# A change to a kernel

A Trainium2 kernel in raw Bass. Each change is traced through the code before it is run; then its result is given, and at the end why.

## The inputs

From the reference program:

~~~python
kernel_name = 'mk_seq_postln_d1_jaxref_r8_5dfa99'
~~~

The reference program's inputs, by name, type and shape:

~~~text
L0_attn_x: float32 [4, 1024, 128]
L0_attn_Wq: float32 [128, 128]
L0_attn_bq: float32 [128]
L0_attn_Wk: float32 [128, 128]
L0_attn_bk: float32 [128]
L0_attn_Wv: float32 [128, 128]
L0_attn_bv: float32 [128]
L0_attn_Wo: float32 [128, 128]
L0_attn_bo: float32 [128]
L0_ffn_router_prob: float32 [4, 256, 4]
L0_ffn_norm_w: float32 [128]
L0_ffn_norm_b: float32 [128]
L0_ffn_q_w: float32 [128, 128]
L0_ffn_q_b: float32 [128]
L0_ffn_k_w: float32 [128, 128]
L0_ffn_k_b: float32 [128]
L0_ffn_v_w: float32 [128, 128]
L0_ffn_v_b: float32 [128]
L0_ffn_o_w: float32 [128, 128]
L0_ffn_o_b: float32 [128]
~~~

## The kernel

This version passes the check below. Parts that the changes do not touch are left out, as marked.

~~~python
from contextlib import ExitStack
import concourse.bass as bass
from concourse import mybir
ALU = mybir.AluOpType
ACT = mybir.ActivationFunctionType
AX_X = mybir.AxisListType.X
F32 = mybir.dt.float32
BF16 = mybir.dt.bfloat16
I32 = mybir.dt.int32
P = 128
B = 4
T = 1024
D = 128
TT = T // P
EPS = 1e-5
H1 = 16
HD1 = D // H1
TOP = T // 5
HALF = TOP // 2
PAIRS = H1 // 2
H2 = 8
HD2 = D // H2
SEG = 4
K_SLOTS = (0, 1, 0, 1, 2, 0)
Q_SLOTS = (0, 0, 1, 1, 0, 2)
SLOTS = len(K_SLOTS)
ROWS = 16 * SLOTS
GUARD = 2
KR = ROWS + GUARD
VW = 32
QTS = 4
RING = 4
M_BANKS = 3
AHEAD = 2
SHIFTS = tuple(range(28, 0, -3)) + (0,)
ROUNDS = len(SHIFTS)
class Layer:
    def __init__(self, index):
        self.one = index == 1
        self.units = PAIRS if self.one else 2 * H2
        self.u0 = 0 if self.one else PAIRS
        self.qw = HALF if self.one else P
        self.nq = QTS * self.qw
        self.scale = HD1 ** -0.5 if self.one else D ** -0.5
        self.hd = HD1 if self.one else HD2
    def slot(self, u):
        return (u if self.one else u // 2) % RING
    def q0(self, u):
        return 0 if self.one else u % 2 * self.nq
L1, L2 = Layer(1), Layer(2)
BANK_STEPS = {"q", "k", "v", "norm", "round", "position", "at", "y", "xt", "q2", "k2", "v2", "ft", "fo"}
PREPARE = ([(1, "q", 0), (2, "q", 1), (3, "squares", 0), (3, "k", 0), (4, "k", 1), (4, "norm", 0), (5, "norm", 1)]
           + [(s, "round", r) for r, s in enumerate((6, 7, 8, 9, 10, 12, 13, 14, 16, 17, 18))]
           + [(19, "positions", 0), (20, "positions", 1), (21, "positions", 2), (21, "positions", 3)]
           + [(19, "v", 0), (20, "v", 1), (22, "position", 0)]
           + [(21 + s // 2, "spread", s) for s in range(SLOTS)])
BETWEEN_1 = [(2, "at", 0), (3, "at", 1), (4, "y", 0), (5, "y", 1), (6, "norm1", 0), (9, "norm2", 0), (12, "norm3", 0),
             (13, "xt", 0), (14, "xt", 1), (15, "q2", 0), (16, "q2", 1), (17, "k2", 0), (18, "k2", 1),
             (19, "v2", 0), (20, "v2", 1)]
BETWEEN_2 = [(2, "at", 0), (3, "at", 1), (4, "y", 0), (5, "y", 1), (6, "norm1", 0), (8, "norm2", 0), (10, "norm3", 0),
             (11, "xt", 0), (12, "xt", 1), (13, "q2", 0), (14, "q2", 1), (15, "k2", 0), (16, "k2", 1),
             (21, "v2", 0), (22, "v2", 1)]
FINISH = [(7, "ft", 0), (8, "ft", 1), (9, "fo", 0), (10, "fo", 1), (11, "norm4", 0), (14, "norm5", 0)]
SEL_VECTOR, SEL_VECTOR_ALONE = 6, 12
VECTOR_STEPS = {"first": 57, "loop1": 110, "last1": 58, "head2": 66, "loop2": 67, "last2": 62, "end": 1}
class Segment:
    def __init__(self, name, before, times, layer=None, after=None, prepare=False, between=False, finish=False):
        self.name, self.layer, self.next_layer = name, layer, after
        self.prepare, self.between, self.finish = prepare, between, finish
        self.units = n = layer.units if layer else 0
        self.slot_kt = (1, 4, 6, 7) if layer is L1 else (1, 5)
        self.slots = len(self.slot_kt)
        self.steps = {}
        for on, todo in ((prepare, PREPARE), (between, BETWEEN_1 if layer is L1 else BETWEEN_2), (finish, FINISH)):
            for slot, step, i in todo if on else ():
                self.steps.setdefault(slot, []).append((step, i))
        order = []
        if layer is None:
            order += [x for slot in sorted(self.steps) for x in self.steps[slot]]
            order += [("gather", 0), ("gather", 1), ("guard", 0)] if after else []
        for u in range(n):
            at = [self.steps.get(u * self.slots + j, []) for j in range(self.slots)]
            guard = [("guard", u + 1)] if self.has(u + 1) else []
            turn = [("turn", u - 1)] if u else []
            if layer.one:
                if u + AHEAD < n or after is L1:
                    order += [("gather", u + AHEAD)]
                order += at[0] + turn + guard + at[1] + ([("scatter", u - 1)] if u else []) + at[2] + at[3]
            else:
                order += at[0] + guard + turn + at[1]
        if layer:
            order += [("turn", n - 1)] + ([("scatter", n - 1)] if layer.one else [])
        uses = [x for x in order if x[0] in ("gather", "guard", "turn", "scatter")]
        self.index = {key: i for i, key in enumerate(uses)}
        steps = [x for x in order if x[0] in BANK_STEPS]
        self.step_index = {key: i for i, key in enumerate(steps)}
        self.uses, self.step_uses, self.times = len(uses), len(steps), times
        self.before_x, self.before_y = before
        self.after = self.before_x + times * len(uses), self.before_y + times * len(steps)
    def has(self, u):
        return u < self.units or self.next_layer is not None
    def layer_of(self, u):
        return self.layer if u < self.units else self.next_layer
    def unit(self, u):
        if u < self.units:
            return self.layer, self.batch, u
        if self.next_layer is self.layer:
            return self.layer, self.batch + 1, u - self.units
        return self.next_layer, 0, u - self.units
    def loads(self, u):
        n = self.units
        if self.layer.one:
            if u + 3 < n or self.next_layer is L1:
                return [u + 3]
            return [n + 2 * (u - 6)] if u >= 6 else []
        return [u + 4] if u % 2 == 0 and self.has(u + 4) else []
    def x0(self):
        return self.it * self.uses + self.before_x
    def at(self, it, batch, other=None, done=None):
        self.it, self.batch, self.other, self.done = it, batch, other, done
        return self
    def x(self, *key):
        return self.it * self.uses + (self.before_x + self.index[key])
    def y(self, *key):
        return self.it * self.step_uses + (self.before_y + self.step_index[key])
# ... lines 126 to 133 left out
    out, before = [], (0, 0)
    for name, times, what in plan:
        out.append(Segment(name, before, times, **what))
        before = out[-1].after
    return out
def run(engine, body):
    first, loop1, last1, head2, loop2, last2, end = segments()
    body(first.at(0, None, 0))
    with engine.Fori(0, B - 1) as i:
        body(loop1.at(i, i, i + 1))
    body(last1.at(0, B - 1, 0))
    body(head2.at(0, 0, 1))
    with engine.Fori(0, B - 2) as i:
        body(loop2.at(i, i + 1, i + 2, i))
    body(last2.at(0, B - 1, None, B - 2))
    body(end.at(0, None, None, B - 1))
def build(nc, t_in, out):
    ctx = ExitStack()
    with ctx:
        def sb(name, shape, dt=F32):
            return ctx.enter_context(nc.sbuf_tensor(name, shape, dt))
        def ps(name, shape, dt=F32):
            return ctx.enter_context(nc.psum_tensor(name, shape, dt))
        def sem(name):
            return ctx.enter_context(nc.semaphore(name))
        def dram(name, shape, dt):
            return nc.dram_tensor(name, shape, dt, kind="Internal").ap()
# ... lines 161 to 213 left out
        mv = sb("mv", [P, TT, 2])
        var = sb("var", [P, TT])
        rstd = sb("rstd", [P, TT])
        eps_t = sb("eps_t", [P, TT])
        power = sb("power", [P, TT])
        keys = sb("keys", [KR, RING, T], BF16)
        queries = sb("queries", [KR, RING, T], BF16)
        values = sb("values", [P, RING, TT * 2 * VW])
        sel = sb("sel", [P, 2, 2, TT, TOP], BF16)
        sel_t = sb("sel_t", [HALF, 2, 2, 2, T], BF16)
        pos_b = sb("pos_b", [HALF, 2, 2, T], BF16)
        probs = sb("probs", [P, RING, 512])
        mx2 = sb("mx_halves", [P, 2, QTS, 2])
        mx = sb("mx", [P, QTS])
        mx_rest = sb("mx_rest", [P, QTS])
        g_part = sb("g_part", [P, 2, GUARD, QTS], BF16)
        g_row = sb("g_row", [GUARD * QTS, RING, P], BF16)
        pv_sb = sb("pv_sb", [P, 2, P])
        den = sb("den", [P, QTS])
        o_sel = sb("o_sel", [HALF, QTS, HD1])
        o_rest = sb("o_rest", [HALF, QTS, HD1])
        o_part = sb("o_part", [HALF, 2, QTS, 3, HD1], BF16)
        mbank = [ps(f"mbank{i}", [P, 512]) for i in range(M_BANKS)]
        sbank = [ps(f"sbank{i}", [P, 512]) for i in range(2)]
        vbank = ps("vbank", [P, 512])
        xbank = ps("xbank", [P, 512])
        ybank = ps("ybank", [P, 512])
        xbank_b, ybank_b = xbank[:, :].bitcast(BF16), ybank[:, :].bitcast(BF16)
        w_in, w_zero = sem("weights_loaded"), sem("weights_zeroed")
        c_pool, c_vec, c_rdy = sem("constants_pool"), sem("constants_vector"), sem("constants_ready")
        xT_in, mid_in, fin_in_s = sem("xT_loaded"), sem("between_loaded"), sem("finish_loaded")
        n2_rdy, cnt_rdy, pos_rdy = sem("norms_ready"), sem("count_ready"), sem("positions_ready")
        pos_out = sem("positions_stored")
        qp_rdy, kp_rdy, qs_rdy = sem("q_parts_ready"), sem("k_parts_ready"), sem("q_slots_ready")
        k1_out, qk2_out = sem("k1_parts_stored"), sem("second_parts_stored")
        p_step, v_step = sem("pool_step"), sem("vector_step")
        kv_in = [sem(f"unit_loaded{i}") for i in range(RING)]
        pb_in = [sem(f"position_rows_loaded{i}") for i in range(2)]
        sel_v, sel_p, selt_v = sem("sel_vector"), sem("sel_pool"), sem("sel_t_ready")
        max_mm, max_red = sem("max_scores"), sem("max_reduced")
        gp_rdy, on_rdy = sem("guard_parts"), sem("outputs_normed")
        x_mm, x_read = sem("unit_bank_written"), sem("unit_bank_read")
        y_mm, y_read = sem("step_bank_written"), sem("step_bank_read")
        guard_in = [sem(f"guard_rows_loaded{i}") for i in range(RING)]
        score_mm, exp_done, pv_mm, pv_ev = sem("scores"), sem("exponentials"), sem("values_added"), sem("values_copied")
        att_out, p_var = sem("attention_stored"), sem("variance_eps")
        x1_rdy, x1_out, xh_rdy = sem("x1_ready"), sem("x1_stored"), sem("x_hat_ready")
        sd_rdy, rt_rdy = sem("variance_ready"), sem("deviation_ready")
        y_rdy, y_out = sem("output_ready"), sem("output_stored")
        p_hold, v_hold, s_hold = sem("pool_hold"), sem("vector_hold"), sem("dma_hold")
        FREE_S, FREE_M, FREE_P, FREE_V, FREE_A = 2, 2, RING, 1, 16
        def unit_no(b, L, u):
            return b * 8 + u if L.one else b * 16 + (B * 8 + u)
        def tile_no(b, L, u, kt):
            return b * (8 * TT) + (u * TT + kt) if L.one else b * (16 * TT) + ((B * 8 + u) * TT + kt)
        def half_no(b, L, u, q, c):
            h = 2 * q + c
            return b * (8 * 2 * QTS) + (u * 2 * QTS + h) if L.one else \
                b * (16 * 2 * QTS) + ((B * 8 + u) * 2 * QTS + h)
        def kv_count(b, L, u):
            return b * 64 + 32 * (u // RING + 1) if L.one else b * 96 + (B * 64 + 48 * (u // 2 // RING + 1))
        def guard_count(b, L, u):
            return b * 64 + 32 * (u // RING + 1) if L.one else b * 128 + (B * 64 + 32 * (u // RING + 1))
        def att_stored(b, L):
            return b * 16 + (FREE_A if L.one else 16 * B + FREE_A)
        def norm_no(seg, which):
            first = {"last1": 0, "head2": 2, "loop2": 4, "last2": 2 * B, "end": 2 * B + 1}[seg.name]
            if seg.name == "loop2":
                return seg.it * 3 + (first + which)
            if seg.name in ("last2", "end"):
                return first + (B - 2)
            return first + which
        def dve_tiles(seg):
            return SEL_VECTOR_ALONE if seg.layer is None else SEL_VECTOR
        def slot_read(engine, seg, u):
            if u >= 3 and ("gather", u - 2) not in seg.index:
                engine.wait_ge(x_mm, seg.x0())
            elif u >= 2 or seg.units:
                engine.wait_ge(x_mm, seg.x("gather", u - 2) + 1)
        block = ctx.enter_context(nc.Block())
        @block.sync
        def _(sp):
# ... lines 296 to 300 left out
            for i, name in enumerate(("bk", "q_b", "k_b", "norm_w", "norm_b")):
                sp.dma_start(cols[:, i:i + 1], t_in[name]).then_inc(w_in, 16)
            sp.sem_inc(att_out, FREE_A)
            sp.wait_ge(w_zero, 2)
            for e in range(SEG):
# ... lines 306 to 308 left out
            def one(dram, b):
                return dram[bass.ds(b, 1)]
            def heads16(dram, b, g):
                return one(dram, b)[:, 16 * g:16 * g + 16].rearrange("b r s t -> (b r s) t")
            def tokens(dram, b):
                return one(dram, b).rearrange("b (a p) d -> (b p) a d", p=P)
            def held(sem_, value):
                sp.wait_ge(sem_, value)
                sp.sem_inc(s_hold, 1)
            def load_unit(L, b, u):
                s, g = L.slot(u), u if L.one else u // 2
                if L.one:
                    sp.dma_start(keys[0:ROWS, s, :], heads16(k1_dram, b, g)).then_inc(kv_in[s], 16)
                    sp.dma_start(values[:, s, :], v1_all[:, g].rearrange("p a b c -> p (a b c)")).then_inc(kv_in[s], 16)
                else:
                    sp.dma_start(keys[0:ROWS, s, :], heads16(k2_dram, b, g)).then_inc(kv_in[s], 16)
                    sp.dma_start(values[:, s, 0:TT * VW], v2_all[:, g].rearrange("p a b -> p (a b)")).then_inc(kv_in[s], 16)
                    sp.dma_start(queries[0:ROWS, s, :], heads16(q2_dram, b, g)).then_inc(kv_in[s], 16)
            def load_positions(b, u):
                sp.dma_start(pos_b[:, u % 2], one(pos_dram, b)[:, 2 * u:2 * u + 2].broadcast_to([HALF, 2, T]))\
                  .then_inc(pb_in[u % 2], 16)
            def guard_rows(seg, u):
                sp.wait_ge(x_read, seg.x("guard", u) + 1)
                L, b, v = seg.unit(u)
                s, q0 = L.slot(v), L.q0(v)
                for g in range(GUARD):
                    sp.dma_start(queries[ROWS + g:ROWS + g + 1, s, q0:q0 + L.nq].rearrange("p (a b) -> p a b", a=QTS),
                                 g_row[QTS * g:QTS * g + QTS, v % RING, 0:L.qw]).then_inc(guard_in[v % RING], 16)
            def units(seg):
                L, b = seg.layer, seg.batch
                for step in UNIT_DMAS.get((seg.name, "start"), ()):
# ... lines 340 to 360 left out
            def load_xT(seg):
                sp.dma_start(xT[:, :], one(t_in["xT"], seg.other).rearrange("b d t -> (b d) t")).then_inc(xT_in, 16)
            def store_k1(seg):
                held(kp_rdy, seg.other + 1)
                for s in range(SLOTS):
                    sp.dma_start(one(k1_dram, seg.other)[:, :, s].rearrange("b d t -> (b d) t"),
                                 k_part[K_SLOTS[s]][:, :]).then_inc(k1_out, 16)
            def store_positions(seg):
                held(pos_rdy, seg.other + 1)
                sp.dma_start(one(pos_dram, seg.other).rearrange("b h t -> (b h) t"), pos_row[0:P:8, :]).then_inc(pos_out, 16)
            def prepared(seg):
                held(k1_out, seg.other * 96 + 96)
                held(y_read, seg.y("v", 1) + 1)
            def load_between(seg):
                held(att_out, att_stored(seg.other, L1) + 16)
                for dst, src in ((x_tok[:, :, :], tokens(t_in["x"], seg.other)),
                                 (att_in[:, :, :].rearrange("p t d -> p (t d)"),
                                  one(att1_dram, seg.other).rearrange("b p n -> (b p) n"))):
                    sp.dma_start(dst, src).then_inc(mid_in, 16)
            def store_x1(seg):
                held(x1_rdy, seg.other + 1)
                sp.dma_start(one(x1_dram, seg.other).rearrange("b p n -> (b p) n"),
                             x1[:, :, :].rearrange("p t d -> p (t d)")).then_inc(x1_out, 16)
            def store_q2(seg):
                held(qp_rdy, seg.other + (B + 1))
                for s in range(SLOTS):
                    sp.dma_start(one(q2_dram, seg.other)[:, :, s].rearrange("b d t -> (b d) t"),
                                 q_part[Q_SLOTS[s]][:, :]).then_inc(qk2_out, 16)
            def store_k2(seg):
                held(kp_rdy, seg.other + (B + 1))
                for s in range(SLOTS):
                    sp.dma_start(one(k2_dram, seg.other)[:, :, s].rearrange("b d t -> (b d) t"),
                                 k_part[K_SLOTS[s]][:, :]).then_inc(qk2_out, 16)
            def projected(seg):
                held(qk2_out, seg.other * 192 + 192)
                held(x1_out, seg.other * 16 + 16)
                held(y_read, seg.y("v2", 1) + 1)
            def load_finish(seg):
                held(att_out, att_stored(seg.done, L2) + 16)
                for dst, src in ((fin_in, att2_dram), (x1_in, x1_dram)):
                    sp.dma_start(dst[:, :, :].rearrange("p t d -> p (t d)"),
                                 one(src, seg.done).rearrange("b p n -> (b p) n")).then_inc(fin_in_s, 16)
            def store_output(seg):
                held(y_rdy, seg.done + 1)
                sp.dma_start(tokens(out, seg.done), y_sb[:, :, :]).then_inc(y_out, 16)
            def output_stored(seg):
                held(y_out, seg.done * 16 + 16)
            UNIT_DMAS = {("loop1", "start"): (load_xT,), ("last1", "start"): (load_between,),
# ... lines 409 to 435 left out
            sp.wait_ge(y_out, B * 16)
            sp.wait_ge(att_out, 2 * B * 16 + FREE_A)
        @block.gpsimd
        def _(pool):
# ... lines 440 to 453 left out
            def split(no, src, part, rdy):
                n = no * 3
                pool.tensor_tensor(part[0][:, :], src[:, :], ones_t[:, :], ALU.mult).then_inc(p_step, 1)
                pool.wait_ge(p_step, n + 1)
                pool.tensor_tensor(rest[:, :], src[:, :], part[0][:, :], ALU.subtract).then_inc(p_step, 1)
                pool.wait_ge(p_step, n + 2)
                pool.tensor_tensor(part[1][:, :], rest[:, :], ones_t[:, :], ALU.mult).then_inc(p_step, 1)
                pool.wait_ge(p_step, n + 3)
                pool.tensor_tensor(part[2][:, :], rest[:, :], part[1][:, :], ALU.subtract).then_inc(rdy, 1)
            def split_q(seg):
                pool.wait_ge(y_read, seg.y("q", 1) + 1)
                split(seg.other * 2, q32, q_part, qp_rdy)
            def split_k(seg):
                pool.wait_ge(y_read, seg.y("k", 1) + 1)
                pool.wait_ge(qp_rdy, seg.other + 1)
                split(seg.other * 2 + 1, k32, k_part, kp_rdy)
            def split_q2(seg):
                pool.wait_ge(y_read, seg.y("q2", 1) + 1)
                split(seg.other * 2 + 2 * B, q32, q_part, qp_rdy)
            def split_k2(seg):
                pool.wait_ge(y_read, seg.y("k2", 1) + 1)
                pool.wait_ge(qp_rdy, seg.other + (B + 1))
                split(seg.other * 2 + (2 * B + 1), k32, k_part, kp_rdy)
            def sel_tiles(seg, u):
                n, v = seg.units, seg.unit(u)[2]
                if seg.prepare and u >= n:
                    pool.wait_ge(y_read, seg.y("position", 0) + 1)
                slot_read(pool, seg, u)
                pool.sem_inc(p_hold, 1)
                for i in range(dve_tiles(seg), 16):
                    h, t = i // TT, i % TT
                    ins = pool.tensor_scalar(sel[:, v % 2, h, t, :], iota_u[:, :], pos_col[:, t, 2 * v + h:2 * v + h + 1],
                                             None, ALU.is_equal)
                ins.then_inc(sel_p, 1)
            def deviations(no):
                pool.wait_ge(sd_rdy, no + 1)
                pool.tensor_tensor(var[:, :], mv[:, :, 1], eps_t[:, :], ALU.add).then_inc(p_var, 1)
                pool.wait_ge(p_var, no + 1)
                pool.tensor_tensor(rstd[:, :], var[:, :], power[:, :], ALU.pow).then_inc(rt_rdy, 1)
            def body(seg):
                if seg.name == "first":
                    split_q(seg)
                    split_k(seg)
                    for u in range(3):
                        sel_tiles(seg, u)
                elif seg.layer is L1:
                    for u in range(L1.units):
                        if seg.prepare and u == 1:
                            split_q(seg)
                        if seg.prepare and u == 2:
                            split_k(seg)
                        if seg.between and u in (1, 2):
                            deviations(norm_no(seg, u - 1))
                        if seg.layer_of(u + 3) is L1:
                            sel_tiles(seg, u + 3)
                    if seg.between:
# ... lines 510 to 521 left out
        @block.scalar
        def _(act):
            def exps(seg, u, kt):
                L, n = seg.layer, tile_no(seg.batch, seg.layer, u, kt)
                act.wait_ge(score_mm, n + 1)
                act.wait_ge(pv_mm, n + (1 - RING + FREE_P))
                act.activation(probs[:, kt % RING, 0:L.nq], sbank[kt % 2][:, 0:L.nq], ACT.Exp,
                               scale=L.scale).then_inc(exp_done, 1)
            def copy_queries(seg, u):
                act.wait_ge(x_mm, seg.x("gather", u) + 1)
                v = seg.unit(u)[2]
                act.activation(queries[0:ROWS, v % RING, 0:L1.nq], xbank[0:ROWS, 0:L1.nq], ACT.Copy).then_inc(x_read, 1)
            def copy_values(seg, u):
                L = seg.layer
                act.wait_ge(pv_mm, tile_no(seg.batch, L, u, TT - 1) + (1 + FREE_P))
                act.activation(pv_sb[:, u % 2, 0:L.qw], vbank[:, 0:L.qw], ACT.Copy).then_inc(pv_ev, 1)
            def halves(dst, i):
                return dst[:, 512 * i:512 * i + 512]
            def step(seg, name, i):
                if name == "spread":
                    if i == 0:
                        act.wait_ge(qp_rdy, seg.other + 1)
                    to = q_slots[:, :, :, :].rearrange("p t (g h) (x d s) -> p (t g) h x d s", h=2, x=2, s=SLOTS)
                    frm = q_part[Q_SLOTS[i]][:, :].rearrange("p (a h d) -> p a h d", h=2, d=HD1)
                    for h in range(2):
                        act.activation(to[:, :, h, h, :, i], frm[:, :, h, :], ACT.Copy).then_inc(qs_rdy, 1)
                if name not in ("q", "k", "v", "norm", "at", "xt", "q2", "k2", "v2", "ft"):
                    return
                act.wait_ge(y_mm, seg.y(name, i) + 1)
                if name == "q":
                    ins = act.activation(halves(q32, i), ybank[:, :], ACT.Copy)
                elif name == "k":
                    ins = act.activation(halves(k32, i), ybank[:, :], ACT.Identity, bias=cols[:, 0:1])
                elif name == "v":
                    if seg.layer is not None and i == 0:
                        act.wait_ge(kv_in[3], kv_count(seg.batch, L1, 7))
                        act.wait_ge(kv_in[2], kv_count(seg.batch, L1, 6))
                        act.wait_ge(kv_in[1], kv_count(seg.batch, L1, 5))
                        act.wait_ge(kv_in[0], kv_count(seg.batch, L1, 4))
                    frm = ybank[:, :].rearrange("p (t g h d) -> p g t h d", g=PAIRS, h=2, d=HD1)
                    act.activation(v1_all[:, :, 4 * i:4 * i + 4, 0, 0:HD1], frm[:, :, :, 0, :], ACT.Copy)
                    ins = act.activation(v1_all[:, :, 4 * i:4 * i + 4, 1, 0:HD1], frm[:, :, :, 1, :], ACT.Copy)
                elif name == "norm":
                    ins = act.activation(halves(norms, i), ybank[:, :], ACT.Copy)
                elif name == "at":
                    ins = act.activation(halves(tr, i), ybank[:, :], ACT.Copy)
                elif name == "xt":
                    ins = act.activation(halves(tr, i), ybank[:, :], ACT.Identity, bias=cols[:, 4:5], scale=cols[:, 3:4])
# ... lines 570 to 573 left out
                elif name == "v2":
                    if seg.layer is L2 and i == 0:
                        for s in range(RING):
                            act.wait_ge(kv_in[s], kv_count(seg.batch, L2, 8 + 2 * s))
                    ins = act.activation(v2_all[:, :, 4 * i:4 * i + 4, 0:HD2],
                                         ybank[:, :].rearrange("p (t h d) -> p h t d", h=H2, d=HD2), ACT.Copy)
                elif name == "ft":
                    ins = act.activation(halves(fin_tr, i), ybank[:, :], ACT.Copy)
                ins.then_inc(y_read, 1)
            def slot(seg, n):
                for name, i in seg.steps.get(n, ()):
                    step(seg, name, i)
            def body(seg):
                L = seg.layer
                if L is None:
                    for n in sorted(seg.steps):
                        slot(seg, n)
                    if seg.prepare:
                        for u in range(AHEAD):
                            copy_queries(seg, u)
                    return
                for u in range(L.units):
                    for kt in range(TT):
                        exps(seg, u, kt)
                        if kt == 1 and u:
                            copy_values(seg, u - 1)
                        if kt == 0 and ("gather", u + AHEAD) in seg.index:
                            copy_queries(seg, u + AHEAD)
                        for j, at in enumerate(seg.slot_kt):
                            if kt == at:
                                slot(seg, u * seg.slots + j)
                copy_values(seg, L.units - 1)
            act.sem_inc(exp_done, FREE_S)
            act.sem_inc(pv_ev, FREE_V)
            act.wait_ge(c_rdy, 1)
            act.wait_ge(w_in, 16 * (7 + 4 + 5 + 2 * SEG))
            run(act, body)
        @block.vector
        def _(dve):
            STEPS = VECTOR_STEPS
            done = [0, 0]
            def own(seg, ins):
                done[1] += 1
                ins.then_inc(v_step, 1)
                dve.wait_ge(v_step, seg.it * STEPS[seg.name] + (done[0] + done[1]))
            dve.memset(ones_row[:, :], 1.0).then_inc(c_vec, 1)
            dve.memset(ones_t[:, :], 1.0).then_inc(c_vec, 1)
# ... lines 621 to 627 left out
            dve.memset(v2_all[:, :, :, HD2:HD2 + 1], 1.0).then_inc(c_vec, 1)
            dve.memset(q_slots[:, :, :, :].rearrange("p a b c -> p (a b c)").bitcast(F32), 0.0).then_inc(c_vec, 1)
            dve.wait_ge(c_pool, 8)
            dve.tensor_copy(ident_b[:, :], ident[:, :]).then_inc(c_vec, 1)
            dve.tensor_copy(iota_u[:, :], iota_i[:, :]).then_inc(c_vec, 1)
            dve.tensor_copy(iota_p[:, :], iota_pi[:, :]).then_inc(c_vec, 1)
            dve.tensor_scalar(lane[:, 1:2], lane[:, 0:1], 7, None, ALU.bitwise_and).then_inc(c_vec, 1)
            dve.wait_ge(c_vec, 14)
            for r in range(ROUNDS - 1):
                dve.tensor_scalar(digit[:, r:r + 1], lane[:, 1:2], SHIFTS[r], None, ALU.logical_shift_left).then_inc(c_vec, 1)
            dve.tensor_scalar(digit[:, ROUNDS - 1:], lane[:, 1:2], 1, None, ALU.min).then_inc(c_vec, 1)
            dve.wait_ge(c_vec, 14 + ROUNDS)
            dve.sem_inc(max_red, FREE_M)
            dve.nop().then_inc(c_rdy, 1)
            def squares(seg):
                dve.wait_ge(y_read, seg.y("q", 1) + 1)
                own(seg, dve.tensor_tensor(cum[:, :], q32[:, :], q32[:, :], ALU.mult))
                own(seg, dve.tensor_reduce(n2[:, :], cum[:, :].rearrange("p (a d) -> p a d", d=HD1), AX_X, ALU.add))
                dve.tensor_copy(n2rep[:, :, :, :].rearrange("p t h c -> p (t h) c"),
                                n2[:, :].rearrange("p (a o) -> p a o", o=1).broadcast_to([P, TT * H1, 8])).then_inc(n2_rdy, 1)
            def round_start(seg, r):
                if r == 0:
                    dve.wait_ge(y_read, seg.y("norm", 1) + 1)
                    own(seg, dve.memset(found[:, 0:1], 0))
                own(seg, dve.tensor_tensor(found[:, 1:2], found[:, 0:1], digit[:, r:r + 1], ALU.bitwise_or))
                own(seg, dve.tensor_scalar(cmp[:, :], norms[:, :], found[:, 1:2].bitcast(F32), None, ALU.is_ge,
                                           ALU.add, accum_out=count[:, 0:1]))
                dve.tensor_scalar(count_b[:, :], count[:, 0:1], TOP - 0.5, None, ALU.is_ge).then_inc(cnt_rdy, 1)
            def round_finish(seg, r):
                dve.wait_ge(y_mm, seg.y("round", r) + 1)
                dve.tensor_scalar(count[:, 1:2], ybank[:, 0:1], -1.0, float(1 << SHIFTS[r]), ALU.add, ALU.mult)\
                   .then_inc(y_read, 1)
                dve.wait_ge(y_read, seg.y("round", r) + 1)
                if r < ROUNDS - 1:
                    own(seg, dve.tensor_copy(found[:, 2:3], count[:, 1:2]))
                else:
                    own(seg, dve.tensor_scalar(found[:, 2:3], count[:, 1:2], 1.0, None, ALU.min))
                own(seg, dve.tensor_tensor(found[:, 0:1], found[:, 0:1], found[:, 2:3], ALU.bitwise_or))
            def positions(seg, part):
                limit = found[:, 0:1].bitcast(F32)
                if part == 0:
                    own(seg, dve.tensor_scalar(cmp[:, :], norms[:, :], limit, None, ALU.is_gt, ALU.add,
                                               accum_out=count[:, 0:1]))
                    own(seg, dve.tensor_scalar(count[:, 1:2], count[:, 0:1], -1.0, float(TOP), ALU.mult, ALU.add))
                    own(seg, dve.tensor_scalar(norms[:, :], norms[:, :], limit, None, ALU.is_equal))
                elif part == 1:
                    own(seg, dve.tensor_tensor_scan(cum[:, :], ones_t[:, :], norms[:, :], 0.0, ALU.mult, ALU.add))
                    own(seg, dve.scalar_tensor_tensor(norms[:, :], cum[:, :], count[:, 1:2], norms[:, :],
                                                      ALU.is_le, ALU.mult))
                elif part == 2:
                    own(seg, dve.tensor_tensor(cmp[:, :], cmp[:, :], norms[:, :], ALU.add))
                    own(seg, dve.tensor_tensor_scan(cum[:, :], ones_t[:, :], cmp[:, :], 0.0, ALU.mult, ALU.add))
                else:
                    dve.tensor_tensor(pos_row[:, :], cum[:, :], cmp[:, :], ALU.mult).then_inc(pos_rdy, 1)
            def position_columns(seg):
                dve.wait_ge(y_mm, seg.y("position", 0) + 1)
                if seg.layer is not None:
                    dve.wait_ge(sel_p, seg.batch * 8 + 8)
                dve.tensor_copy(pos_col[:, :, :], ybank_b.rearrange("p (t h c) -> p t h c", t=TT, c=8)[:, :, :, 0])\
                   .then_inc(y_read, 1)
                dve.wait_ge(y_read, seg.y("position", 0) + 1)
            def build_sel(seg, u):
                v = seg.unit(u)[2]
                slot_read(dve, seg, u)
                for i in range(dve_tiles(seg)):
                    h, t = i // TT, i % TT
                    ins = dve.tensor_scalar(sel[:, v % 2, h, t, :], iota_u[:, :], pos_col[:, t, 2 * v + h:2 * v + h + 1],
                                            None, ALU.is_equal)
                ins.then_inc(sel_v, 1)
            def build_sel_t(seg, u):
                dve.wait_ge(pb_in[u % 2], seg.batch * 64 + 16 * (u // 2 + 1))
                for h in range(2):
                    for half in range(2):
                        ins = dve.tensor_scalar(sel_t[:, u % 2, h, half, :], pos_b[:, u % 2, h, :],
                                                iota_p[0:HALF, half:half + 1], None, ALU.is_equal)
                ins.then_inc(selt_v, 1)
            def maximum(seg, u, q):
                L, b, v = seg.unit(u)
                for c in range(2):
                    dve.wait_ge(max_mm, half_no(b, L, v, q, c) + 1)
                    dve.tensor_reduce(mx2[0:L.qw, v % 2, q, c:c + 1], mbank[(2 * q + c) % M_BANKS][0:L.qw, :],
                                      AX_X, ALU.max).then_inc(max_red, 1)
            def guard_parts(seg, u):
                L, b, v = seg.unit(u)
                w = L.qw
                dve.wait_ge(max_red, half_no(b, L, v, QTS - 1, 1) + (1 + FREE_M))
                g, m = g_part[0:w, v % 2], mx[0:w, :]
                own(seg, dve.tensor_reduce(m, mx2[0:w, v % 2], AX_X, ALU.max))
                own(seg, dve.tensor_scalar(g[:, 0, :], m, -1.0, None, ALU.mult))
                own(seg, dve.scalar_tensor_tensor(mx_rest[0:w, :], m, -1.0, g[:, 0, :], ALU.mult, ALU.subtract))
                dve.tensor_copy(g[:, 1, :], mx_rest[0:w, :]).then_inc(gp_rdy, 1)
            def guard_copy(seg, u):
                L, b, v = seg.unit(u)
                dve.wait_ge(x_mm, seg.x("guard", u) + 1)
                dve.tensor_copy(g_row[:, v % RING, 0:L.qw], xbank_b[0:GUARD * QTS, 0:L.qw]).then_inc(x_read, 1)
            def norm_outputs(seg, u):
                L, w, d = seg.layer, seg.layer.qw, seg.layer.hd
                x = seg.x("turn", u) + 1
                dve.wait_ge(x_mm, x)
                turned = xbank[0:w, 0:P].rearrange("p (g r) -> p g r", r=VW)
                own(seg, dve.reciprocal(den[0:w, :], turned[:, :, d]))
                share = den[0:w, :].rearrange("p (g o) -> p g o", o=1).broadcast_to([w, QTS, d])
                if not L.one:
                    t0, c0 = QTS * (u % 2), HD2 * (u // 2)
                    if u == 0:
                        dve.wait_ge(att_out, att_stored(seg.batch, L2))
                    dve.tensor_tensor(att[:, t0:t0 + QTS, c0:c0 + HD2], turned[:, :, 0:d], share, ALU.mult).then_inc(x_read, 1)
                    return
                dve.tensor_tensor(o_sel[:, :, :], turned[:, :, 0:d], share, ALU.mult).then_inc(x_read, 1)
                dve.wait_ge(x_read, x)
                parts = o_part[:, u % 2]
                own(seg, dve.tensor_copy(parts[:, :, 0, :], o_sel[:, :, :]))
                own(seg, dve.tensor_tensor(o_rest[:, :, :], o_sel[:, :, :], parts[:, :, 0, :], ALU.subtract))
                own(seg, dve.tensor_copy(parts[:, :, 1, :], o_rest[:, :, :]))
                dve.tensor_tensor(parts[:, :, 2, :], o_rest[:, :, :], parts[:, :, 1, :], ALU.subtract).then_inc(on_rdy, 1)
            def sum_scattered(seg, u):
                dve.wait_ge(x_mm, seg.x("scatter", u) + 1)
                if u == 0:
                    dve.wait_ge(att_out, att_stored(seg.batch, L1))
                x = xbank[:, 0:TT * 2 * 3 * HD1].rearrange("p (t h s d) -> p t h d s", t=TT, h=2, s=3)
                dve.tensor_reduce(att[:, :, 16 * u:16 * u + 8], x[:, :, 0], AX_X, ALU.add)
                dve.tensor_reduce(att[:, :, 16 * u + 8:16 * u + 16], x[:, :, 1], AX_X, ALU.add).then_inc(x_read, 1)
            def statistics(seg, src):
                for t in range(TT):
                    ins = dve.bn_stats(stats[:, t, :], src[:, t, :])
                own(seg, ins)
                dve.sem_inc(v_hold, 1)
                for t in range(TT):
                    ins = dve.bn_aggr(mv[:, t, :], stats[:, t, :])
                ins.then_inc(sd_rdy, 1)
            def normalise(no, src, dst, rdy):
                dve.wait_ge(rt_rdy, no + 1)
                for t in range(TT):
                    ins = dve.tensor_scalar(dst[:, t, :], src[:, t, :], mv[:, t, 0:1], rstd[:, t:t + 1],
                                            ALU.subtract, ALU.mult)
                ins.then_inc(rdy, 1)
            def start(seg, name, i):
# ... lines 765 to 780 left out
            def finish(seg, name, i):
# ... lines 782 to 796 left out
                elif name == "fo":
                    dve.wait_ge(fin_in_s, seg.done * 32 + 32)
                    dve.wait_ge(y_mm, seg.y("fo", i) + 1)
                    dve.scalar_tensor_tensor(fin_in[:, t0:t0 + 4, :].rearrange("p t d -> p (t d)"),
                                             x1_in[:, t0:t0 + 4, :].rearrange("p t d -> p (t d)"), 2.0, ybank[:, :],
                                             ALU.mult, ALU.add).then_inc(y_read, 1)
                    dve.wait_ge(y_read, seg.y("fo", i) + 1)
            def slot(seg, n, between=()):
                for name, i in seg.steps.get(n, ()):
                    start(seg, name, i)
                for work in between:
                    work()
                for name, i in seg.steps.get(n, ()):
                    finish(seg, name, i)
# ... lines 811 to 861 left out
            def body(seg):
                if seg.layer is L1:
                    first_layer(seg)
                elif seg.layer is L2:
                    second_layer(seg)
                elif seg.prepare:
# ... lines 868 to 876 left out
        def _(pe):
            def with_row(dst, lhsT, rhs, bias):
                pe.matmul(dst, lhsT, rhs, start=True, stop=False)
                return pe.matmul(dst, ones_row[:, :], bias, start=False, stop=True)
            def tile(bank, t, w=P):
                return bank[:, t * w:t * w + w]
            def unit_bank(seg, *key):
                if seg.before_x + seg.index[key]:
                    pe.wait_ge(x_read, seg.x(*key))
            def step_bank(seg, *key):
                if seg.before_y + seg.step_index[key]:
                    pe.wait_ge(y_read, seg.y(*key))
            def gather(seg, u):
                unit_bank(seg, "gather", u)
                _, b, v = seg.unit(u)
                if v == 0:
                    pe.wait_ge(qs_rdy, b * 12 + 12)
                pe.wait_ge(sel_v, b * 8 + (v + 1))
                pe.wait_ge(sel_p, b * 8 + (v + 1))
                for h in range(2):
                    for t in range(TT):
                        ins = pe.matmul(xbank[0:ROWS, h * TOP:h * TOP + TOP], q_slots[:, t, 2 * v + h, :],
                                        sel[:, v % 2, h, t, :], start=(t == 0), stop=(t == TT - 1))
                ins.then_inc(x_mm, 1)
            def max_scores(seg, u, q, halves=(0, 1)):
                L, b, v = seg.unit(u)
                s = L.slot(v)
                if q == 0 and 0 in halves:
                    pe.wait_ge(kv_in[s], kv_count(b, L, v))
                    if L.one:
                        pe.wait_ge(x_read, seg.x("gather", u) + 1)
                c0 = L.q0(v) + q * L.qw
                for c in halves:
                    back = 2 if 2 * q + c < 2 else M_BANKS
                    pe.wait_ge(max_red, half_no(b, L, v, q, c) + (1 - back + FREE_M))
                    pe.matmul(mbank[(2 * q + c) % M_BANKS][0:L.qw, :], queries[0:ROWS, s, c0:c0 + L.qw],
                              keys[0:ROWS, s, c * 512:c * 512 + 512], start=True, stop=True).then_inc(max_mm, 1)
            def turn_guard(seg, u):
                L, b, v = seg.unit(u)
                w = L.qw
                unit_bank(seg, "guard", u)
                pe.wait_ge(gp_rdy, unit_no(b, L, v) + 1)
                pe.transpose(xbank_b[0:GUARD * QTS, 0:w], g_part[0:w, v % 2].rearrange("p a b -> p (a b)"),
                             ident_b[0:w, 0:w]).then_inc(x_mm, 1)
            def scores(seg, u, kt):
                L, b = seg.layer, seg.batch
                s, q0 = L.slot(u), L.q0(u)
                if kt == 0:
                    pe.wait_ge(guard_in[u % RING], guard_count(b, L, u))
                pe.wait_ge(exp_done, tile_no(b, L, u, kt) + (1 - 2 + FREE_S))
                pe.matmul(sbank[kt % 2][:, 0:L.nq], keys[:, s, kt * P:kt * P + P],
                          queries[:, s, q0:q0 + L.nq], start=True, stop=True).then_inc(score_mm, 1)
            def add_values(seg, u, kt):
                L, b = seg.layer, seg.batch
                pe.wait_ge(exp_done, tile_no(b, L, u, kt) + (1 + FREE_S))
                if kt == 0:
                    pe.wait_ge(pv_ev, unit_no(b, L, u) + FREE_V)
                s, w = L.slot(u), L.qw
                for g in range(QTS):
                    c = (kt * 2 + g // 2) * VW if L.one else kt * VW
                    ins = pe.matmul(vbank[VW * g:VW * g + VW, 0:w], values[:, s, c:c + VW],
                                    probs[:, kt % RING, g * w:g * w + w], start=(kt == 0), stop=(kt == TT - 1))
                ins.then_inc(pv_mm, 1)
            def values_behind(seg, u, kt):
                if u or kt >= 2:
                    add_values(seg, u if kt >= 2 else u - 1, (kt - 2) % TT)
            def turn_outputs(seg, u):
                L, w = seg.layer, seg.layer.qw
                unit_bank(seg, "turn", u)
                pe.wait_ge(pv_ev, unit_no(seg.batch, L, u) + (1 + FREE_V))
                pe.transpose(xbank[0:w, 0:P], pv_sb[:, u % 2, 0:w], ident[:, :]).then_inc(x_mm, 1)
            def scatter(seg, u):
# ... lines 949 to 1017 left out
            def slot(seg, n):
                for name, i in seg.steps.get(n, ()):
                    step(seg, name, i)
            def first_units(seg):
                for u in range(AHEAD):
                    gather(seg, u)
                for q in range(QTS):
                    max_scores(seg, 0, q)
                turn_guard(seg, 0)
                for q in range(QTS - 1):
                    max_scores(seg, 1, q)
# ... lines 1029 to 1073 left out
            def body(seg):
                if seg.layer is L1:
                    first_layer(seg)
                elif seg.layer is L2:
                    second_layer(seg)
                else:
                    for n in sorted(seg.steps):
                        slot(seg, n)
                    if seg.prepare:
                        first_units(seg)
# ... lines 1084 to 1087 left out
_TURNED = {"WqT": "L0_attn_Wq", "WkT": "L0_attn_Wk", "WvT": "L0_attn_Wv", "WoT": "L0_attn_Wo",
           "q_wT": "L0_ffn_q_w", "k_wT": "L0_ffn_k_w", "v_wT": "L0_ffn_v_w", "o_wT": "L0_ffn_o_w"}
_ROWS = {"bq": "L0_attn_bq", "bv": "L0_attn_bv", "bo": "L0_attn_bo", "v_b": "L0_ffn_v_b", "o_b": "L0_ffn_o_b"}
_COLS = {"bk": "L0_attn_bk", "q_b": "L0_ffn_q_b", "k_b": "L0_ffn_k_b", "norm_w": "L0_ffn_norm_w",
         "norm_b": "L0_ffn_norm_b"}
def kernel(**inputs):
# ... lines 1094 to 1103 left out
    for name, a in given.items():
        a = _np.ascontiguousarray(a)
        arrays[f"in_{name}"] = a
        t_in[name] = nc.dram_tensor(f"in_{name}", a.shape, F32, kind="ExternalInput").ap()
    out = nc.dram_tensor("out", (B, T, D), F32, kind="ExternalOutput").ap()
# ... lines 1109 to 1112 left out
~~~

## The check

Each version is built for the chip and then run in the instruction-level simulator with its race detector on. The run must end, and the outputs must be finite and agree with the reference within bounds. A version can fail by a data race, a semaphore race, a deadlock, NaN or inf, wrong values, a read of memory that it has not written, or a refusal by the build. The simulator fills memory that was never written with NaN and refuses most reads of bytes that still belong to an earlier tile.

## Change 1, to the kernel above

~~~diff
--- before.py
+++ after.py
@@ -61,8 +61,8 @@
              (11, "xt", 0), (12, "xt", 1), (13, "q2", 0), (14, "q2", 1), (15, "k2", 0), (16, "k2", 1),
              (21, "v2", 0), (22, "v2", 1)]
 FINISH = [(7, "ft", 0), (8, "ft", 1), (9, "fo", 0), (10, "fo", 1), (11, "norm4", 0), (14, "norm5", 0)]
-SEL_VECTOR, SEL_VECTOR_ALONE = 6, 12
-VECTOR_STEPS = {"first": 57, "loop1": 110, "last1": 58, "head2": 66, "loop2": 67, "last2": 62, "end": 1}
+SEL_VECTOR, SEL_VECTOR_ALONE = 4, 12
+VECTOR_STEPS = {"first": 56, "loop1": 94, "last1": 42, "head2": 50, "loop2": 51, "last2": 47, "end": 1}
 class Segment:
     def __init__(self, name, before, times, layer=None, after=None, prepare=False, between=False, finish=False):
         self.name, self.layer, self.next_layer = name, layer, after
@@ -223,9 +223,9 @@
         sel_t = sb("sel_t", [HALF, 2, 2, 2, T], BF16)
         pos_b = sb("pos_b", [HALF, 2, 2, T], BF16)
         probs = sb("probs", [P, RING, 512])
+        max_sb = sb("max_sb", [P, 2, 512], BF16)
         mx2 = sb("mx_halves", [P, 2, QTS, 2])
         mx = sb("mx", [P, QTS])
-        mx_rest = sb("mx_rest", [P, QTS])
         g_part = sb("g_part", [P, 2, GUARD, QTS], BF16)
         g_row = sb("g_row", [GUARD * QTS, RING, P], BF16)
         pv_sb = sb("pv_sb", [P, 2, P])
@@ -251,6 +251,7 @@
         pb_in = [sem(f"position_rows_loaded{i}") for i in range(2)]
         sel_v, sel_p, selt_v = sem("sel_vector"), sem("sel_pool"), sem("sel_t_ready")
         max_mm, max_red = sem("max_scores"), sem("max_reduced")
+        max_cp, copy_red = sem("max_copied"), sem("max_copy_reduced")
         gp_rdy, on_rdy = sem("guard_parts"), sem("outputs_normed")
         x_mm, x_read = sem("unit_bank_written"), sem("unit_bank_read")
         y_mm, y_read = sem("step_bank_written"), sem("step_bank_read")
@@ -261,7 +262,7 @@
         sd_rdy, rt_rdy = sem("variance_ready"), sem("deviation_ready")
         y_rdy, y_out = sem("output_ready"), sem("output_stored")
         p_hold, v_hold, s_hold = sem("pool_hold"), sem("vector_hold"), sem("dma_hold")
-        FREE_S, FREE_M, FREE_P, FREE_V, FREE_A = 2, 2, RING, 1, 16
+        FREE_S, FREE_C, FREE_P, FREE_V, FREE_A = 2, 2, RING, 1, 16
         def unit_no(b, L, u):
             return b * 8 + u if L.one else b * 16 + (B * 8 + u)
         def tile_no(b, L, u, kt):
@@ -270,6 +271,12 @@
             h = 2 * q + c
             return b * (8 * 2 * QTS) + (u * 2 * QTS + h) if L.one else \
                 b * (16 * 2 * QTS) + ((B * 8 + u) * 2 * QTS + h)
+        def copied(L, q):
+            return L.one and q % 2 == 1
+        def freed(b, L, u, q, c):
+            if L.one:
+                return b * 32 + (u * 4 + q // 2 * 2 + c + 1)
+            return b * 128 + (B * 32 + u * 8 + 2 * q + c + 1)
         def kv_count(b, L, u):
             return b * 64 + 32 * (u // RING + 1) if L.one else b * 96 + (B * 64 + 48 * (u // 2 // RING + 1))
         def guard_count(b, L, u):
@@ -531,6 +538,14 @@
                 act.wait_ge(x_mm, seg.x("gather", u) + 1)
                 v = seg.unit(u)[2]
                 act.activation(queries[0:ROWS, v % RING, 0:L1.nq], xbank[0:ROWS, 0:L1.nq], ACT.Copy).then_inc(x_read, 1)
+            def copy_maxima(seg, u, q):
+                L, b, v = seg.unit(u)
+                for c in range(2):
+                    n = freed(b, L, v, q, c)
+                    act.wait_ge(max_mm, half_no(b, L, v, q, c) + 1)
+                    act.wait_ge(copy_red, n + (FREE_C - 2))
+                    act.activation(max_sb[0:L.qw, c, :], mbank[(2 * q + c) % M_BANKS][0:L.qw, :], ACT.Copy)\
+                       .then_inc(max_cp, 1)
             def copy_values(seg, u):
                 L = seg.layer
                 act.wait_ge(pv_mm, tile_no(seg.batch, L, u, TT - 1) + (1 + FREE_P))
@@ -591,10 +606,16 @@
                     if seg.prepare:
                         for u in range(AHEAD):
                             copy_queries(seg, u)
+                        for u, q in ((0, 1), (0, 3), (1, 1)):
+                            copy_maxima(seg, u, q)
                     return
                 for u in range(L.units):
                     for kt in range(TT):
                         exps(seg, u, kt)
+                        if L.one and kt == 0 and seg.layer_of(u + 1) is L1:
+                            copy_maxima(seg, u + 1, 3)
+                        if L.one and kt == 4 and seg.layer_of(u + AHEAD) is L1:
+                            copy_maxima(seg, u + AHEAD, 1)
                         if kt == 1 and u:
                             copy_values(seg, u - 1)
                         if kt == 0 and ("gather", u + AHEAD) in seg.index:
@@ -605,6 +626,7 @@
                 copy_values(seg, L.units - 1)
             act.sem_inc(exp_done, FREE_S)
             act.sem_inc(pv_ev, FREE_V)
+            act.sem_inc(copy_red, FREE_C)
             act.wait_ge(c_rdy, 1)
             act.wait_ge(w_in, 16 * (7 + 4 + 5 + 2 * SEG))
             run(act, body)
@@ -637,7 +659,6 @@
                 dve.tensor_scalar(digit[:, r:r + 1], lane[:, 1:2], SHIFTS[r], None, ALU.logical_shift_left).then_inc(c_vec, 1)
             dve.tensor_scalar(digit[:, ROUNDS - 1:], lane[:, 1:2], 1, None, ALU.min).then_inc(c_vec, 1)
             dve.wait_ge(c_vec, 14 + ROUNDS)
-            dve.sem_inc(max_red, FREE_M)
             dve.nop().then_inc(c_rdy, 1)
             def squares(seg):
                 dve.wait_ge(y_read, seg.y("q", 1) + 1)
@@ -704,18 +725,26 @@
             def maximum(seg, u, q):
                 L, b, v = seg.unit(u)
                 for c in range(2):
-                    dve.wait_ge(max_mm, half_no(b, L, v, q, c) + 1)
-                    dve.tensor_reduce(mx2[0:L.qw, v % 2, q, c:c + 1], mbank[(2 * q + c) % M_BANKS][0:L.qw, :],
-                                      AX_X, ALU.max).then_inc(max_red, 1)
+                    to = mx2[0:L.qw, v % 2, q, c:c + 1]
+                    if copied(L, q):
+                        dve.wait_ge(max_cp, freed(b, L, v, q, c))
+                        dve.tensor_scalar(max_sb[0:L.qw, c, :], max_sb[0:L.qw, c, :], 1.0, None, ALU.mult, ALU.max,
+                                          accum_out=to).then_inc(copy_red, 1)
+                    else:
+                        dve.wait_ge(max_mm, half_no(b, L, v, q, c) + 1)
+                        dve.tensor_reduce(to, mbank[(2 * q + c) % M_BANKS][0:L.qw, :], AX_X, ALU.max).then_inc(max_red, 1)
             def guard_parts(seg, u):
                 L, b, v = seg.unit(u)
                 w = L.qw
-                dve.wait_ge(max_red, half_no(b, L, v, QTS - 1, 1) + (1 + FREE_M))
+                if L.one:
+                    dve.wait_ge(max_red, freed(b, L, v, QTS - 2, 1))
+                    dve.wait_ge(copy_red, freed(b, L, v, QTS - 1, 1) + FREE_C)
+                else:
+                    dve.wait_ge(max_red, freed(b, L, v, QTS - 1, 1))
                 g, m = g_part[0:w, v % 2], mx[0:w, :]
                 own(seg, dve.tensor_reduce(m, mx2[0:w, v % 2], AX_X, ALU.max))
                 own(seg, dve.tensor_scalar(g[:, 0, :], m, -1.0, None, ALU.mult))
-                own(seg, dve.scalar_tensor_tensor(mx_rest[0:w, :], m, -1.0, g[:, 0, :], ALU.mult, ALU.subtract))
-                dve.tensor_copy(g[:, 1, :], mx_rest[0:w, :]).then_inc(gp_rdy, 1)
+                dve.scalar_tensor_tensor(g[:, 1, :], m, -1.0, g[:, 0, :], ALU.mult, ALU.subtract).then_inc(gp_rdy, 1)
             def guard_copy(seg, u):
                 L, b, v = seg.unit(u)
                 dve.wait_ge(x_mm, seg.x("guard", u) + 1)
@@ -737,8 +766,8 @@
                 dve.wait_ge(x_read, x)
                 parts = o_part[:, u % 2]
                 own(seg, dve.tensor_copy(parts[:, :, 0, :], o_sel[:, :, :]))
-                own(seg, dve.tensor_tensor(o_rest[:, :, :], o_sel[:, :, :], parts[:, :, 0, :], ALU.subtract))
-                own(seg, dve.tensor_copy(parts[:, :, 1, :], o_rest[:, :, :]))
+                dve.tensor_tensor(o_rest[:, :, :], o_sel[:, :, :], parts[:, :, 0, :], ALU.subtract)
+                own(seg, dve.tensor_tensor(parts[:, :, 1, :], o_sel[:, :, :], parts[:, :, 0, :], ALU.subtract))
                 dve.tensor_tensor(parts[:, :, 2, :], o_rest[:, :, :], parts[:, :, 1, :], ALU.subtract).then_inc(on_rdy, 1)
             def sum_scattered(seg, u):
                 dve.wait_ge(x_mm, seg.x("scatter", u) + 1)
@@ -898,6 +927,17 @@
                         ins = pe.matmul(xbank[0:ROWS, h * TOP:h * TOP + TOP], q_slots[:, t, 2 * v + h, :],
                                         sel[:, v % 2, h, t, :], start=(t == 0), stop=(t == TT - 1))
                 ins.then_inc(x_mm, 1)
+            def bank_emptied(seg, L, b, v, h):
+                if h >= M_BANKS:
+                    h -= M_BANKS
+                elif v or seg.units:
+                    if v == 0 and seg.name == "last1":
+                        L, b, v = L1, B, 0
+                    v, h = v - 1, (6, 7, 5)[h]
+                else:
+                    return
+                q, c = h // 2, h % 2
+                pe.wait_ge(max_cp if copied(L, q) else max_red, freed(b, L, v, q, c))
             def max_scores(seg, u, q, halves=(0, 1)):
                 L, b, v = seg.unit(u)
                 s = L.slot(v)
@@ -907,8 +947,7 @@
                         pe.wait_ge(x_read, seg.x("gather", u) + 1)
                 c0 = L.q0(v) + q * L.qw
                 for c in halves:
-                    back = 2 if 2 * q + c < 2 else M_BANKS
-                    pe.wait_ge(max_red, half_no(b, L, v, q, c) + (1 - back + FREE_M))
+                    bank_emptied(seg, L, b, v, 2 * q + c)
                     pe.matmul(mbank[(2 * q + c) % M_BANKS][0:L.qw, :], queries[0:ROWS, s, c0:c0 + L.qw],
                               keys[0:ROWS, s, c * 512:c * 512 + 512], start=True, stop=True).then_inc(max_mm, 1)
             def turn_guard(seg, u):
~~~

### Trace

1. The diff, hunk by hunk.
 - `SEL_VECTOR` goes from 6 to 4, and `VECTOR_STEPS` is recounted.
 - `max_sb` [P, 2, 512] BF16 is added and `mx_rest` goes.
 - Semaphores `max_cp` and `copy_red` are added. `FREE_M` goes and `FREE_C = 2` comes.
 - `copied` and `freed` are added: the counts for `max_red`, `max_cp` and `copy_red`.
 - ScalarE gains `copy_maxima` (mbank to `max_sb`), called at the end of "first" and at kt 0 and kt 4 of layer-1 units, plus `act.sem_inc(copy_red, FREE_C)`.
 - VectorE loses `dve.sem_inc(max_red, FREE_M)`.
 - `maximum` takes odd q of layer 1 from `max_sb`.
 - `guard_parts` waits on two semaphores and drops one instruction.
 - `norm_outputs` drops one `own` and forms part 1 from `o_sel`.
 - PE's `max_scores` waits through the new `bank_emptied`.

2. Selection tiles. VectorE now builds i = 0..3 and Pool `range(4, 16)`, both through `dve_tiles(seg)`; in "first" the split stays 12 and 4. Each side still gives one increment on its last tile, so PE's `sel_v` and `sel_p` waits at `b * 8 + (v + 1)` still cover all 16 tiles. Both sides wait through `slot_read`. The counts are unaffected.

3. Do the new `VECTOR_STEPS` match the removed `own` calls? `guard_parts` loses one per unit, and `norm_outputs` one per layer-1 unit.
 - "first" guards unit 0: 57 − 1 = 56.
 - loop1 and last1 guard units 1..8 and turn 0..7: 110 − 16 = 94 and 58 − 16 = 42.
 - head2 and loop2 guard units 1..16: 66 − 16 = 50 and 67 − 16 = 51.
 - last2 guards 1..15: 62 − 15 = 47.

 All six numbers agree, so `v_step` waits stay exact over loop trips.

4. `norm_outputs`: the `o_rest` subtraction carries no increment, yet `parts[:, :, 2, :]` reads `o_rest`. Is that read ordered? Between them stands `own(seg, dve.tensor_tensor(parts[:, :, 1, :], ...))`, which waits for that later instruction's completion. The Trainium skill's PSUM page calls the VectorE queue strict FIFO, and its VectorE page says a following op does not start until the pipe empties while a read-after-write still wants a semaphore. The semaphore here is on the instruction behind the writer, so its arrival covers both. Part 1 itself reads only `o_sel` and part 0, already owned. Its value, the difference rounded to bf16, equals the old copy of `o_rest`. The next unit's `o_rest` write lies behind further owned steps.

5. `guard_parts`: `g[:, 1, :]` is now written directly as bf16 from `m` and `g[:, 0, :]`, both owned. Rounding once at the output matches the old fp32 value copied to bf16. The next write of `mx` follows waits on later `max_red` and `copy_red` increments of the same engine, so the old reader has finished.

6. `freed` by numbers. In layer 1 the uncopied q are 0 and 2, the copied 1 and 3: four increments each per unit, 32 per batch. For u = 0: q0 gives 1, 2; q2 gives 3, 4 on `max_red`; q1 gives 1, 2 and q3 gives 3, 4 on `max_cp`. Layer 2 uses `max_red` for all eight halves: it starts at B * 32 = 128 plus 1, adding 128 per batch. `guard_parts` for unit 0 waits `max_red` 4 and `copy_red` 4 + 2 = 6, exactly all its halves.

7. ScalarE's copy order: "first" does (0,1), (0,3), (1,1), n = 1..6. loop1 at u = 0 does (1,3), n = 7, 8, then (2,1), n = 9, 10. At u = 7 come (8,3) and (9,1), the next batch's units 0 and 1. last1 stops through `layer_of` at (7,3). Every n appears once and in order, so `max_cp` equals n.

8. `max_sb` reuse: copy n writes slot c, last used by copy n − 2. It waits `copy_red >= n`; with the 2 preset, that means n − 2 reductions are done. VectorE waits `max_cp` n before reading. Could the two incrementers of `copy_red` race? ScalarE's preset precedes its first copy, and each VectorE increment depends on a copy, so the preset always comes first. The written rows 0:102 are exactly the rows read.

9. Operands: ScalarE may read fp32 PSUM and write bf16 SBUF; `tensor_scalar` with `ALU.max` and `accum_out` has the form of the passing `is_ge`/`add` count, with an fp32 accumulator in `mx2`. In and out are the same bytes at the same pattern, so no partial overlap arises. Is a bf16-rounded maximum harmful? The same m goes into the guard rows for every key of a query, so the shift cancels in the division by `turned[:, :, d]`. A rounding of up to 2^-8 relative only moves exponents slightly.

10. `bank_emptied`: banks are h mod 3. For h ≥ 3 the last occupant is h − 3; for h = 0, 1, 2 it is the previous unit's 6, 7, 5. Layer 1: h3 waits h0 (`max_red`), h5 waits h2 (`max_cp`), h6 waits h3 (`max_cp`). Unit 1, h0 in "first" waits `max_cp` 3, which is (0, h6). In loop1 at v = 0, v − 1 = −1 gives b * 32 − 1 for h6; the last unit of batch b − 1 gives (b − 1) * 32 + 28 + 3, the same. In last1 the switch to L1, B, −1 gives 127 and 128, the ends of layer 1. Layer 2 at v = 0 of a later batch likewise lands on unit 15. In "first" unit 0 returns with fresh banks. Every mbank writer thus waits for its actual reader, ScalarE or VectorE, so bank collisions are closed.

11. Deadlock: ScalarE now blocks in program order on `max_mm`. In "first", PE issues gathers 0 and 1, all of unit 0, then `turn_guard`, then unit 1 q 0..2; copies (0,1), (0,3) need only those and VectorE's reductions, and (1,1) comes after `gp_rdy`. No cycle is seen.

12. In the units, ScalarE after `exps(u, 0)` waits for both halves of (u+1, 3). PE may proceed through `scores(u, 2)`, since that needs only `exp_done` of kt 0. After `exps(u, 4)` it waits for (u+2, 1), with PE free through kt 6. The layout left by `first_units` (unit 1 through h5) fits h6, h7 early in a unit and h2, h3 near its middle, but PE's and VectorE's `first_layer` are left out. The h7 write also needs VectorE to have read (u+1, h4), and h3 needs (u+2, h0). VectorE's wait for `turn` u−1 needs `copy_values` at kt 1, after the kt 0 copy; whether (u+1, 2) is reduced before it cannot be read here. Nothing printed forms a cycle.

13. Space: `max_sb` adds 2048 bytes per partition and `mx_rest` returns 16; the total cannot be formed with allocations left out.

14. Weighing: counts, bank reuse and `max_sb` reuse all close. The riskiest new access is PE rewriting an mbank that ScalarE copies, closed by `pe.wait_ge(max_cp if copied(L, q) else max_red, freed(b, L, v, q, c))`. The residual risk is a stall of ScalarE against the unprinted unit schedule. The forecast is a pass.

Verdict before the run: it passes the check (chance of passing: 73 in 100).

### Result

The version passed the check.

## Why change 1 passed

A near version failed with a data race:

~~~text
RaceCondition: Single-core race (core 0)
WRITE(max_out) without proper synchronization with prior op WRITE(max_out) which is DVE instruction #143, but this WRITE is only synchronized with DVE instructions through #141.
Prior Instruction I-4251 : DVE TensorScalarPtr wait:S[max_copied]>=1 out=[dt.bfloat16@max_out_set:[[512, 102], [1, 512]], dt.float32@mx_halves_set+2:[[16, 102], [1, 1]]] in=[dt.bfloat16@max_sb_set:[[1024, 102], [1, 512]], 1] op0=AluOpType.mult reverse0=False op1=AluOpType.max reverse1=False apply_transpose=False is_tensor_scalar_addr=False is_scalar_tensor_tensor=False is_tensor_tensor_scan=False negate_second_output=False  update:S[max_copy_reduced]++1
[cut]
~~~

From that version to this one:

~~~diff
--- before.py
+++ after.py
@@ -225,5 +225,4 @@
         probs = sb("probs", [P, RING, 512])
         max_sb = sb("max_sb", [P, 2, 512], BF16)
-        max_out = sb("max_out", [P, 512], BF16)
         mx2 = sb("mx_halves", [P, 2, QTS, 2])
         mx = sb("mx", [P, QTS])
@@ -730,5 +729,5 @@
                     if copied(L, q):
                         dve.wait_ge(max_cp, freed(b, L, v, q, c))
-                        dve.tensor_scalar(max_out[0:L.qw, :], max_sb[0:L.qw, c, :], 1.0, None, ALU.mult, ALU.max,
+                        dve.tensor_scalar(max_sb[0:L.qw, c, :], max_sb[0:L.qw, c, :], 1.0, None, ALU.mult, ALU.max,
                                           accum_out=to).then_inc(copy_red, 1)
                     else:
~~~

The riskiest place is the throw-away elementwise output of the copied maxima. `dve.tensor_scalar(max_sb[0:L.qw, c, :], max_sb[0:L.qw, c, :], ...)` writes 512 bf16 values on 102 rows although only `accum_out` is wanted.

In place, each write to slot c is ordered behind the previous one. Reduction n waits `max_cp` n, and ScalarE's copy n first waits `copy_red >= n`. Of that n, 2 is the preset, so reduction n − 2, the last user of the slot, has completed. For n = 3, `copy_red` 3 means reduction 1 is done.

The near version wrote every copied reduction into one `max_out`. The named prior op waits `S[max_copied]>=1` and writes `mx_halves_set+2`, so it is unit 0, q = 1, c = 0. The second op is not named; likely it is c = 1. That one waits `max_cp` 2, whose copy needs only the preset 2, so nothing orders it behind the first: "only synchronized with DVE instructions through #141".

The deciding rule comes from the message: same-engine program order does not order two VectorE writes to the same bytes for the checker. The Trainium skill's VectorE page says the pipeline drain is not a data-visibility fence, but its measured cases are read-after-write; the two-write case on a chip is not run.

The trace in hindsight. The decisive steps are 8 and 9 together: 8 gives the chain `copy_red >= n`, then `max_cp` n, and 9 notes that input and output are the same bytes. Step 8 speaks of VectorE reading the slot and does not spell out that the reduction also writes it, but the same chain orders those writes.



Step 12 rested on the left-out `first_layer` code, and step 11 on the printed part of `first_units`. The result settles both for the simulator: the run ended. It also settles step 13, the space total that could not be formed, and step 9's doubt about rounding the maximum to bf16, within the check's bounds.

To carry over. When a VectorE instruction is used only for its accumulator output, trace its elementwise output as a real write: check that a completion wait orders each write to those bytes behind the previous one, even on the same engine.
